# A change to a kernel

A Trainium2 kernel in raw Bass. Each change is traced through the code before it is run; then its result is given, and at the end why.

## The inputs

From the reference program:

~~~python
kernel_name = 'mk_metaformer_d1_conv_nchw256_r2_adef15'
~~~

The reference program's inputs, by name, type and shape:

~~~text
x: float32 [16, 128, 32, 32]
L0_conv_W_qkv: float32 [384, 128]
L0_conv_W_out: float32 [128, 128]
L0_conv_b_out: float32 [128]
L0_conv_g_norm: float32 [128]
L0_conv_g_out: float32 [128]
L0_ffn_gate_w: float32 [128, 8]
L0_ffn_gate_b: float32 [8]
L0_ffn_W1: float32 [8, 128, 256]
L0_ffn_b1: float32 [8, 256]
L0_ffn_W2: float32 [8, 256, 128]
L0_ffn_b2: float32 [8, 128]
~~~

## The kernel

This version passes the check below. Parts that the changes do not touch are left out, as marked.

~~~python
from contextlib import ExitStack
import concourse.bass as bass
from concourse import mybir
ALU = mybir.AluOpType
ACT = mybir.ActivationFunctionType
X_AXIS = mybir.AxisListType.X
F32 = mybir.dt.float32
BF16 = mybir.dt.bfloat16
I32 = mybir.dt.int32
P = 128
BATCH, CH, TOK = 16, 128, 1024
TILES = TOK // P
HALF = TOK // 2
HT = HALF // P
HEADS, HEAD_DIM = 4, 32
EXPERTS, HIDDEN = 8, 256
KT = HIDDEN // P
LN_C_EPS, LN_T_EPS, RMS_EPS = 1e-6, 1e-5, 1e-12
GROUPS = (2,) * 8
MAX_GROUP = max(GROUPS)
FIRST = tuple(sum(GROUPS[:g]) for g in range(len(GROUPS)))
ROWS = 256
SUB = ROWS // P
BLOCKS = tuple(2 * TOK * size // ROWS + EXPERTS - 1 for size in GROUPS)
BLOCK0 = tuple(sum(BLOCKS[:g]) for g in range(len(GROUPS)))
MAX_BLOCKS, ALL_BLOCKS = max(BLOCKS), sum(BLOCKS)
MOST = MAX_GROUP * TOK // ROWS
CAP = MAX_GROUP * TOK + ROWS
REGION = EXPERTS * CAP + (EXPERTS - 1) * ROWS
WROW = 2 * HIDDEN + KT + CH + 2
B1_COL, B2_COL = 2 * HIDDEN, 2 * HIDDEN + KT
QKV = 3 * P + 2
RING = 6
VALUES = 4
X1_RING, XF_RING, BACK_RING, YG_RING, OUT_RING = 8, 2, 3, 16, 4
PERIOD = 32
PE_SLOT = {"X0": 0, "X1": 2, "Q0": 10, "Q1": 11, "Q2": 12, "Q3": 13, "Q4": 14, "Q5": 15, "Q6": 16, "Q7": 17,
           "KT": 23.5, "KB": 26.5, "C": 33, "T0": 34.5, "T1": 36.5, "CT": 37, "M": 40.5, "F0": 45, "F1": 46.5,
           "G0": 66, "G1": 68, "L": 72, "count": 84}
BANK_OF = {"X0": 2, "X1": 2, "Q0": 2, "Q1": 3, "Q2": 2, "Q3": 3, "Q4": 2, "Q5": 3, "Q6": 2, "Q7": 3, "KT": 0, "KB": 0,
           "C": 3, "T0": 1, "T1": 3, "CT": 0, "M": 0, "F0": 0, "F1": 1, "G0": 0, "G1": 2, "L": 1, "count": 2,
           "Y0": 3, "Y1": 1}
ACT_SLOT = {"x_tok0": 1, "x_tok1": 3, "qkv": 10.5, "exp_q": 26, "exp_k": 29.5, "q_ch0": 35.75, "q_ch1": 37.75,
            "ctx_t": 39, "square0": 45.75, "square1": 47.25, "xf_ch0": 67.25, "xf_ch1": 69.25, "exp": 76.5}
DVE_SLOT = {"bn1_0": 2.5, "bn1_1": 4.5, "stats1": 6, "k_part": 20, "q_max": 22, "q_shift": 23, "k_max": 25,
            "k_shift": 28, "q_sum": 28.25, "q_norm": 31, "ctx": 35, "mix": 42.5, "ss0": 47, "ss1": 48.5,
            "norm0": 52, "norm1": 54, "x1": 56, "bn2_0": 57.5, "bn2_1": 59, "stats2": 61, "xf0": 64, "xf1": 66,
            "scores": 74, "pick": 78.5, "place": 86, "table": 88}
POOL_SLOT = {"r1": 7.5, "rms": 50, "r2": 62, "send": 90}
LOAD_X = -10
UP, DOWN = 3.75, 7.5
BLOCK_AFTER, FETCH_AFTER, ADD = 112, 10, 5
def group_of(n):
    return max(g for g in range(len(GROUPS)) if FIRST[g] <= n)
def group_of_block(q):
    return max(g for g in range(len(GROUPS)) if BLOCK0[g] <= q)
def start_slot(g):
    ready = PERIOD * (FIRST[g] + GROUPS[g] - 1) + BLOCK_AFTER
    return ready if g == 0 else max(ready, start_slot(g - 1) + PERIOD * GROUPS[g - 1])
def block_slot(q):
    g = group_of_block(q)
    return start_slot(g) + 4 * PERIOD * GROUPS[g] * (q - BLOCK0[g]) // BLOCKS[g] / 4
def fetch_slot(n, t):
    g = group_of(n)
    done = start_slot(g) + PERIOD * GROUPS[g] + FETCH_AFTER
    turn = PERIOD * -(-(done - FETCH_AFTER) // PERIOD) + FETCH_AFTER
    return turn + PERIOD * (n - FIRST[g]) + 2 * t
def join_slot(n, h):
    return fetch_slot(n, (h + 1) * HT - 1) + ADD + 1
BLOCK_SLOT = [block_slot(q) for q in range(ALL_BLOCKS)]
FETCH_SLOT = [[fetch_slot(n, t) for t in range(TILES)] for n in range(BATCH)]
JOIN_SLOT = [[join_slot(n, h) for h in range(2)] for n in range(BATCH)]
END = max(FETCH_SLOT[BATCH - 1]) + 30
def bank_order():
    uses = [(PERIOD * n + PE_SLOT[name], n, name) for n in range(BATCH) for name in PE_SLOT if name in BANK_OF]
    uses += [(JOIN_SLOT[n][h], n, f"Y{h}") for n in range(BATCH) for h in range(2)]
    return sorted(uses)
def wait(eng, sem, value):
    if value > 0:
        eng.wait_ge(sem, value)
def uses_before(q, r):
    return (q - r + RING - 1) // RING
def build(nc, x, w_qkv, w_out, b_out, g_norm, g_out, gate_w, gate_b, w1, b1, w2, b2, out):
    x_dram = x.rearrange("b c h w -> (b c) (h w)")
    out_dram = out.rearrange("b c h w -> (b c) (h w)")
    rows_in = [nc.dram_tensor(f"rows_in{i}", [REGION, CH], F32, kind="Internal").ap() for i in range(2)]
    rows_out = [nc.dram_tensor(f"rows_out{i}", [MAX_BLOCKS * ROWS, CH], F32, kind="Internal").ap() for i in range(2)]
    experts = nc.dram_tensor("experts", [EXPERTS * P, WROW], F32, kind="Internal").ap()
    with ExitStack() as ctx:
        def sb(name, shape, dt=F32):
            return ctx.enter_context(nc.sbuf_tensor(name, shape, dt))
        def sem(name):
            return ctx.enter_context(nc.semaphore(name))
        ab = ctx.enter_context(nc.psum_tensor("ab", [P, 4, HALF], F32))
        h_ps = ctx.enter_context(nc.psum_tensor("h_ps", [P, 2, HALF], F32))
        t_ps = ctx.enter_context(nc.psum_tensor("t_ps", [P, HALF], F32))
        y_ps = ctx.enter_context(nc.psum_tensor("y_ps", [P, HALF], F32))
        ident = sb("ident", [P, P])
        ones = sb("ones", [P, P])
        ones_bf = sb("ones_bf", [P, P], BF16)
        before_bf = sb("before_bf", [P, P], BF16)
        zeros = sb("zeros", [P, ROWS * CH // P])
        head_mask = sb("head_mask", [P, P])
        minus_half = sb("minus_half", [P, TILES])
        rms_eps = sb("rms_eps", [P, TILES])
        rank = sb("rank", [P, EXPERTS])
        region_i = sb("region_i", [P, EXPERTS], I32)
        region = sb("region", [P, EXPERTS])
        full_i = sb("full_i", [P, MOST], I32)
        full = sb("full", [P, MOST])
        upto_i = sb("upto_i", [P, EXPERTS, EXPERTS], I32)
        upto = sb("upto", [P, EXPERTS, EXPERTS])
        block_i = sb("block_i", [P, MAX_BLOCKS], I32)
        block_no = sb("block_no", [P, MAX_BLOCKS])
        block_row = sb("block_row", [P, MAX_BLOCKS])
        g_norm_bc = sb("g_norm_bc", [P, P])
        g_out_bc = sb("g_out_bc", [P, P])
        b_out_bc = sb("b_out_bc", [P, P])
        gate_b_bc = sb("gate_b_bc", [P, EXPERTS])
        gate_w_sb = sb("gate_w_sb", [P, EXPERTS])
        w_mean = sb("w_mean", [P, 3])
        wqkv_raw = sb("wqkv_raw", [P, 3, P])
        wqkv_c = sb("wqkv_c", [P, 3, P])
        w_out_raw = sb("w_out_raw", [P, P])
        b1_raw = sb("b1_raw", [EXPERTS * KT, P])
        b1_t = sb("b1_t", [P, EXPERTS * KT])
        wqkv_t = sb("wqkv_t", [P, 3 * P])
        w_out_t = sb("w_out_t", [P, P])
        x_sb = sb("x_sb", [P, 2, TOK])
        x_tok = sb("x_tok", [P, 2, TILES, CH])
        bn1 = sb("bn1", [P, TILES, 6])
        st1 = sb("st1", [P, 5, TILES])
        r1 = sb("r1", [P, TILES])
        qkv = sb("qkv", [P, TILES, QKV])
        q_stat = sb("q_stat", [P, 3, TILES * HEADS])
        k_part = sb("k_part", [P, P])
        k_max = sb("k_max", [P, 1])
        k_diag = sb("k_diag", [P, P])
        k_recip = sb("k_recip", [P, 1])
        ctx_d = sb("ctx_d", [P, P])
        ctx_t = sb("ctx_t", [P, P])
        mix = sb("mix", [P, 2, P])
        q_ch = sb("q_ch", [P, 2, TOK])
        square = sb("square", [P, 2, HALF])
        ss = sb("ss", [P, 2, TILES])
        r_rms = sb("r_rms", [P, TILES])
        x1_tok = sb("x1_tok", [P, X1_RING, TILES, CH])
        bn2 = sb("bn2", [P, TILES, 6])
        st2 = sb("st2", [P, 6, TILES])
        r2 = sb("r2", [P, TILES])
        xf_tok = sb("xf_tok", [P, XF_RING, TILES, CH])
        xf_ch = sb("xf_ch", [P, TOK])
        gate = sb("gate", [P, 6, TILES, EXPERTS])
# ... lines 154 to 158 left out
        start_row = sb("start_row", [P, 2, EXPERTS])
        share = sb("share", [P, X1_RING, 2, TILES])
        row_of = sb("row_of", [P, X1_RING, 2, TILES], I32)
        row_back = sb("row_back", [P, BACK_RING, MAX_GROUP, 2, TILES], I32)
        row_f = sb("row_f", [P, MAX_GROUP, 2, TILES])
        tab = sb("tab", [P, 6, EXPERTS])
        tab_m = sb("tab_m", [P, EXPERTS, MOST])
        tab_e = sb("tab_e", [P, EXPERTS, EXPERTS])
        tab_b = sb("tab_b", [P, 2, MAX_BLOCKS, EXPERTS])
        tab_s = sb("tab_s", [P, 2, MAX_BLOCKS])
        moved = sb("moved", [P, MAX_GROUP, 2, TILES, EXPERTS])
        moved_by = sb("moved_by", [P, MAX_GROUP, 2, TILES])
        plan = sb("plan", [P, 2, 2 * MAX_BLOCKS + EXPERTS], I32)
        xb = sb("xb", [P, RING, SUB, CH])
        wb = sb("wb", [P, RING, WROW])
        xt = sb("xt", [P, 2, ROWS])
        hid = sb("hid", [P, 2, KT, ROWS])
        yb = sb("yb", [P, RING, SUB, CH])
        y_rows = sb("y_rows", [P, YG_RING, 2, CH])
        out_sb = sb("out_sb", [P, OUT_RING, HALF])
        s_load_qkv, s_load_small, s_experts = sem("load_qkv"), sem("load_small"), sem("experts_in_dram")
        s_spare = sem("spare_rows_zeroed")
# ... lines 181 to 210 left out
        s_stored = [sem(f"block_stored{r}") for r in range(RING)]
        s_fetched = [sem(f"rows_fetched{r}") for r in range(YG_RING)]
        s_half, s_added = sem("first_share_added"), sem("both_shares_added")
        s_join, s_out_sb = sem("out_transposed"), sem("out_half_done")
        s_out = [sem(f"out_stored{r}") for r in range(OUT_RING)]
        ST1, ST2, GATE, PLACE, PLAN = 5, 7, 16, 5, 17
        WREADY = 4
        POOL_CONSTS = 6 + EXPERTS
        READ_OUT = {"F0": (s_y, 2, 1), "F1": (s_y, 2, 2), "X0": (s_x_tok, 2, 1), "X1": (s_x_tok, 2, 2),
                    "G0": (s_xf_ch, 2, 1), "G1": (s_xf_ch, 2, 2), "C": (s_ctx, 2, 2), "CT": (s_ctx_t, 1, 1),
                    "M": (s_mix, 1, 1), "KT": (s_k_max, 2, 1), "KB": (s_k_sub, 1, 1), "L": (s_gate, GATE, 1),
                    "count": (s_place, PLACE, 2), "T0": (s_q_ch, 2, 1), "T1": (s_q_ch, 2, 2), "Y0": (s_out_sb, 2, 1),
                    "Y1": (s_out_sb, 2, 2)}
        READ_OUT.update({f"Q{t}": (s_qkv, TILES, t + 1) for t in range(TILES)})
        order = bank_order()
        last_read = {}
        for i, (_, n, name) in enumerate(order):
            last_read[n, name] = None, 0
            for _, m, other in reversed(order[:i]):
                if BANK_OF[other] == BANK_OF[name]:
                    s, per, k = READ_OUT[other]
                    last_read[n, name] = s, m * per + k
                    break
        def all_stored(eng, blocks):
            for r in range(RING):
                eng.wait_ge(s_stored[r], 16 * uses_before(blocks, r))
        def ticks():
            first = int(LOAD_X * 4)
            for tick in range(first, int(END * 4)):
                yield tick / 4
        block = ctx.enter_context(nc.Block())
        @block.sync
        def _(sp):
            def load_x(n):
                wait(sp, s_qkv_mm, (n - 1) * TILES)
                sp.dma_start(x_sb[:, n % 2, :], x_dram[n * P:(n + 1) * P, :]).then_inc(s_x_in[n % 2], 16)
            def values(at, count, top):
                _, got = nc.values_load_multi_w_load_instructions(
                    at, engines=[mybir.EngineType.SP], min_val=0, max_val=top,
                    skip_runtime_bounds_check_because="rows and experts are counted on the chip and clamped there")
                return got
            def zero_tails(p):
                sp.wait_ge(s_plan, PLAN * (p + 1))
                wait(sp, s_bt, BLOCK0[p - 1] if p > 0 else 0)
                first = 2 * MAX_BLOCKS
                for row in values(plan[0:1, p % 2, first:first + EXPERTS], EXPERTS, EXPERTS * CAP - ROWS):
                    sp.dma_start(rows_in[p % 2][bass.ds(row, ROWS), :].rearrange("(p s) c -> p (s c)", s=SUB),
                                 zeros[:, :]).then_inc(s_zeroed, 16)
            def load_block(q, rows):
                p = group_of_block(q)
                j, r = q - BLOCK0[p], q % RING
                if j == 0:
                    for n in range(FIRST[p], FIRST[p] + GROUPS[p]):
                        sp.wait_ge(s_sent[n % 4], 256 * (n // 4 + 1))
                    sp.wait_ge(s_zeroed, 16 * EXPERTS * (p + 1))
                if q == 0:
                    sp.wait_ge(s_experts, 16 * 5)
                    sp.wait_ge(s_spare, 16 * 2 * (EXPERTS - 1))
                if j % VALUES == 0:
                    some = min(VALUES, BLOCKS[p] - j)
                    rows[0] = values(plan[0:1, p % 2, j:j + some], some, REGION - ROWS)
                    rows[1] = values(plan[0:1, p % 2, MAX_BLOCKS + j:MAX_BLOCKS + j + some], some, (EXPERTS - 1) * P)
                wait(sp, s_bt, q - RING + 1)
                sp.dma_start(xb[:, r, :, :].rearrange("p s c -> p (s c)"),
                             rows_in[p % 2][bass.ds(rows[0][j % VALUES], ROWS), :].rearrange("(p s) c -> p (s c)", s=SUB)
                             ).then_inc(s_xb[r], 16)
                wait(sp, s_yb, q - RING + 1)
                sp.dma_start(wb[:, r, 0:B2_COL + CH],
                             experts[bass.ds(rows[1][j % VALUES], P), 0:B2_COL + CH]).then_inc(s_wb[r], 16)
            def store_block(q):
                p = group_of_block(q)
                j, r = q - BLOCK0[p], q % RING
                if j == 0 and p > 0:
                    wait(sp, s_added, TILES * FIRST[p - 1])
                sp.wait_ge(s_yb, q + 1)
                sp.dma_start(rows_out[p % 2][j * ROWS:(j + 1) * ROWS, :].rearrange("(p s) c -> p (s c)", s=SUB),
                             yb[:, r, :, :].rearrange("p s c -> p (s c)")).then_inc(s_stored[r], 16)
            def store_out(n, h):
                half = 2 * n + h
                sp.wait_ge(s_out_sb, half + 1)
                sp.dma_start(out_dram[n * P:(n + 1) * P, h * HALF:(h + 1) * HALF],
                             out_sb[:, half % OUT_RING, :]).then_inc(s_out[half % OUT_RING], 16)
            def load_experts():
                for k in range(KT):
                    sp.dma_start(wide[:, :, HIDDEN + k * CH:HIDDEN + (k + 1) * CH],
                                 w2[:, k * P:(k + 1) * P, :]).then_inc(s_experts, 16)
                sp.dma_start(wide[:, :, 0:HIDDEN], w1).then_inc(s_experts, 16)
                sp.dma_start(wide[:, :, B2_COL:B2_COL + CH],
                             b2.unsqueeze(1).broadcast_to((EXPERTS, P, CH))).then_inc(s_experts, 16)
                sp.wait_ge(s_wready, WREADY)
                sp.dma_start(wide[:, :, B1_COL:B2_COL].rearrange("e p k -> p e k"),
                             b1_t[:, :].rearrange("p (e k) -> p e k", k=KT)).then_inc(s_experts, 16)
                sp.wait_ge(s_const, POOL_CONSTS)
                for i in range(2):
                    for j in range(EXPERTS - 1):
                        spare = rows_in[i][EXPERTS * CAP + j * ROWS:EXPERTS * CAP + (j + 1) * ROWS, :]
                        sp.dma_start(spare.rearrange("(p s) c -> p (s c)", s=SUB), zeros[:, :]).then_inc(s_spare, 16)
            wide = experts.rearrange("(e p) w -> e p w", p=P)
            load_x(0)
            sp.dma_start(wqkv_raw[:, :, :], w_qkv.rearrange("(j o) c -> o j c", j=3)).then_inc(s_load_qkv, 16)
            sp.dma_start(g_norm_bc[:, :], g_norm.partition_broadcast(P)).then_inc(s_load_qkv, 16)
            load_x(1)
            load_experts()
            rows = {}
            for g in ticks():
                for n in range(2, BATCH):
                    if g == PERIOD * n + LOAD_X:
                        load_x(n)
                for p in range(len(GROUPS)):
                    if g == PERIOD * (FIRST[p] + GROUPS[p] - 1) + DVE_SLOT["table"] + 3:
                        zero_tails(p)
                for q in range(ALL_BLOCKS):
                    if g == BLOCK_SLOT[q] - 4:
                        load_block(q, rows)
                    if g == BLOCK_SLOT[q] + DOWN + 3:
                        store_block(q)
                for n in range(BATCH):
                    for h in range(2):
                        if g == JOIN_SLOT[n][h] + 2.5:
                            store_out(n, h)
            for r in range(OUT_RING):
                sp.wait_ge(s_out[r], 16 * (2 * BATCH // OUT_RING))
        @block.gpsimd
        def _(pool):
            pool.memset(ident[:, :], 0.0).then_inc(s_ident, 1)
            pool.memset(ones[:, :], 1.0).then_inc(s_const, 1)
            pool.memset(minus_half[:, :], -0.5).then_inc(s_const, 1)
            pool.memset(rms_eps[:, :], RMS_EPS).then_inc(s_const, 1)
            pool.memset(ones_bf[:, :], 1.0).then_inc(s_const, 1)
            pool.memset(zeros[:, :], 0.0).then_inc(s_const, 1)
            pool.memset(qkv[:, :, 3 * P:QKV], 1.0).then_inc(s_const, 1)
            for e in range(EXPERTS):
                pool.memset(rank[:, e:e + 1], float(EXPERTS - e)).then_inc(s_const, 1)
            pool.memset(before_bf[:, :], 1.0).then_inc(s_before, 1)
            pool.wait_ge(s_ident, 1)
            pool.affine_select(out=ident[:, :], in_=ident[:, :], compare_op=ALU.not_equal, fill=1.0,
                               base=0, pattern=[[-1, P]], channel_multiplier=1).then_inc(s_ident, 1)
            pool.wait_ge(s_before, 1)
            pool.affine_select(out=before_bf[:, :], in_=before_bf[:, :], compare_op=ALU.is_gt, fill=0.0,
                               base=0, pattern=[[1, P]], channel_multiplier=-1).then_inc(s_before, 1)
            pool.iota(region_i[:, :], pattern=[[CAP, EXPERTS]], base=0, channel_multiplier=0).then_inc(s_index, 1)
            pool.iota(full_i[:, :], pattern=[[ROWS, MOST]], base=0, channel_multiplier=0).then_inc(s_index, 1)
            pool.iota(upto_i[:, :, :], pattern=[[1, EXPERTS], [-1, EXPERTS]], base=0,
                      channel_multiplier=0).then_inc(s_index, 1)
            pool.iota(block_i[:, :], pattern=[[1, MAX_BLOCKS]], base=0, channel_multiplier=0).then_inc(s_index, 1)
            def power(n, s):
                if s == POOL_SLOT["r1"]:
                    wait(pool, s_qkv, n * TILES)
                    pool.wait_ge(s_st1, n * ST1 + ST1)
                    pool.tensor_tensor(r1[:, :], st1[:, 4, :], minus_half[:, :], ALU.pow).then_inc(s_r1, 1)
                if s == POOL_SLOT["rms"]:
                    wait(pool, s_y, n * 2)
                    pool.wait_ge(s_ss, n * 2 + 2)
                    pool.tensor_tensor(ss[:, 1, :], ss[:, 0, :], rms_eps[:, :], ALU.add).then_inc(s_rms, 1)
                    pool.wait_ge(s_rms, n * 2 + 1)
                    pool.tensor_tensor(r_rms[:, :], ss[:, 1, :], minus_half[:, :], ALU.pow).then_inc(s_rms, 1)
                if s == POOL_SLOT["r2"]:
                    wait(pool, s_xf, n * 2)
                    pool.wait_ge(s_st2, n * ST2 + ST2)
                    pool.tensor_tensor(r2[:, :], st2[:, 3, :], minus_half[:, :], ALU.pow).then_inc(s_r2, 1)
            def send(n, i):
                t, k = i // 2, i % 2
                if i == 0:
                    pool.wait_ge(s_xf, n * 2 + 2)
                    pool.wait_ge(s_place, PLACE * (n + 1))
                    g = group_of(n)
                    wait(pool, s_bt, BLOCK0[g - 1] if g > 0 else 0)
                pool.indirect_dma_start(
                    out=rows_in[group_of(n) % 2],
                    out_offset=bass.IndirectOffsetOnAxis(ap=row_of[:, n % X1_RING, k, t:t + 1], axis=0),
                    in_=xf_tok[:, n % XF_RING, t, :], in_offset=None).then_inc(s_sent[n % 4], 16)
            def fetch(n, i):
                t, k, p = i // 2, i % 2, group_of(n)
                r = (n * TILES + t) % YG_RING
                if i == 0:
                    pool.wait_ge(s_back, p + 1)
                    all_stored(pool, BLOCK0[p] + BLOCKS[p])
                if k == 0:
                    wait(pool, s_added, n * TILES + t + 1 - YG_RING)
                pool.indirect_dma_start(
                    out=y_rows[:, r, k, :], out_offset=None, in_=rows_out[p % 2][0:BLOCKS[p] * ROWS, :],
                    in_offset=bass.IndirectOffsetOnAxis(
                        ap=row_back[:, p % BACK_RING, n - FIRST[p], k, t:t + 1], axis=0)
                ).then_inc(s_fetched[r], 16)
            pool.wait_ge(s_const, POOL_CONSTS)
            for g in ticks():
                for n in range(BATCH):
                    power(n, g - PERIOD * n)
                    for i in range(2 * TILES):
                        if g == PERIOD * n + POOL_SLOT["send"] + i:
                            send(n, i)
                        if g == FETCH_SLOT[n][0] + i:
                            fetch(n, i)
        @block.scalar
        def _(act):
            act.dma_start(w_out_raw[:, :], w_out).then_inc(s_load_small, 16)
            act.dma_start(g_out_bc[:, :], g_out.partition_broadcast(P)).then_inc(s_load_small, 16)
            act.dma_start(b_out_bc[:, :], b_out.partition_broadcast(P)).then_inc(s_load_small, 16)
            act.dma_start(gate_b_bc[:, :], gate_b.partition_broadcast(P)).then_inc(s_load_small, 16)
            act.dma_start(gate_w_sb[:, :], gate_w).then_inc(s_load_small, 16)
            act.dma_start(b1_raw[:, :], b1.rearrange("e (k p) -> (e k) p", p=P)).then_inc(s_load_small, 16)
            def attention(n, s):
                for h in [h for h in range(2) if s == ACT_SLOT[f"x_tok{h}"]]:
                    if h == 0:
                        wait(act, s_x1, n - 1)
                    act.wait_ge(s_x_tr, n * 2 + h + 1)
                    act.activation(x_tok[:, n % 2, h * HT:(h + 1) * HT, :].rearrange("p t c -> p (t c)"),
                                   ab[:, BANK_OF[f"X{h}"], :], ACT.Copy).then_inc(s_x_tok, 1)
                for t in [t for t in range(TILES) if s == ACT_SLOT["qkv"] + t]:
                    if t == 0:
                        act.wait_ge(s_r1, n + 1)
                        act.wait_ge(s_const, POOL_CONSTS)
                        wait(act, s_c_mm, n)
                        wait(act, s_q_tr, n * 2)
                    act.wait_ge(s_qkv_mm, n * TILES + t + 1)
                    act.activation(qkv[:, t, 0:3 * P], ab[:, BANK_OF[f"Q{t}"], 0:3 * P], ACT.Copy,
                                   scale=r1[:, t:t + 1]).then_inc(s_qkv, 1)
                if s == ACT_SLOT["exp_q"]:
                    act.wait_ge(s_q_sub, n + 1)
                    act.activation(qkv[:, :, 0:P], qkv[:, :, 0:P], ACT.Exp).then_inc(s_exp_q, 1)
                if s == ACT_SLOT["exp_k"]:
                    act.wait_ge(s_k_sub, n + 1)
                    act.activation(qkv[:, :, P:2 * P], qkv[:, :, P:2 * P], ACT.Exp).then_inc(s_exp_k, 1)
                for h in [h for h in range(2) if s == ACT_SLOT[f"q_ch{h}"]]:
                    act.wait_ge(s_q_tr, n * 2 + h + 1)
                    if h == 0:
                        wait(act, s_fin, (n - 1) * 2)
                    act.activation(q_ch[:, n % 2, h * HALF:(h + 1) * HALF], ab[:, BANK_OF[f"T{h}"], :],
                                   ACT.Copy).then_inc(s_q_ch, 1)
                if s == ACT_SLOT["ctx_t"]:
                    act.wait_ge(s_ct_mm, n + 1)
                    wait(act, s_m_mm, n)
                    act.activation(ctx_t[:, :], ab[:, BANK_OF["CT"], 0:P], ACT.Copy).then_inc(s_ctx_t, 1)
                for h in [h for h in range(2) if s == ACT_SLOT[f"square{h}"]]:
                    wait(act, s_ss, (n - 1) * 2 + h + 1)
                    act.wait_ge(s_fin, n * 2 + h + 1)
                    act.activation(square[:, h, :], ab[:, BANK_OF[f"F{h}"], :], ACT.Square).then_inc(s_square, 1)
                for h in [h for h in range(2) if s == ACT_SLOT[f"xf_ch{h}"]]:
                    act.wait_ge(s_g_tr, n * 2 + h + 1)
                    if h == 0:
                        wait(act, s_lg_mm, n)
                    act.activation(xf_ch[:, h * HALF:(h + 1) * HALF], ab[:, BANK_OF[f"G{h}"], :],
                                   ACT.Copy).then_inc(s_xf_ch, 1)
                if s == ACT_SLOT["exp"]:
                    act.wait_ge(s_gate, n * GATE + 3)
                    act.activation(gate[:, 2, :, :], gate[:, 1, :, :], ACT.Exp).then_inc(s_gate_exp, 1)
            def take_xt(q):
                act.wait_ge(s_bt, q + 1)
                wait(act, s_up, q - 1)
                act.activation(xt[:, q % 2, :], t_ps[:, 0:ROWS], ACT.Copy).then_inc(s_xt, 1)
            def gelu(q, k):
                act.wait_ge(s_up, q + 1)
                if k == 0:
                    wait(act, s_down, q - 1)
                act.activation(hid[:, q % 2, k, :], h_ps[:, q % 2, k * ROWS:(k + 1) * ROWS], ACT.Gelu,
                               bias=wb[:, q % RING, B1_COL + k:B1_COL + k + 1]).then_inc(s_gelu, 1)
            def take_out(n, h):
                half = 2 * n + h
                r = half % OUT_RING
                act.wait_ge(s_join, half + 1)
                wait(act, s_out[r], 16 * (half // OUT_RING))
                act.activation(out_sb[:, r, :], ab[:, BANK_OF[f"Y{h}"], :], ACT.Copy).then_inc(s_out_sb, 1)
            for g in ticks():
# ... lines 474 to 486 left out
        def _(dve):
            def then(ins, sem, value):
                ins.then_inc(sem, 1)
                dve.wait_ge(sem, value)
# ... lines 491 to 502 left out
            then(dve.tensor_reduce(w_mean[:, :], wqkv_c[:, :, :], X_AXIS, ALU.add), s_wqkv, 2)
            then(dve.tensor_scalar(w_mean[:, :], w_mean[:, :], 1.0 / CH, None, ALU.mult), s_wqkv, 3)
            for j in range(3):
                dve.tensor_scalar(wqkv_raw[:, j, :], wqkv_c[:, j, :], w_mean[:, j:j + 1], None,
                                  ALU.subtract).then_inc(s_wqkv, 1)
            dve.wait_ge(s_wtr, 1)
            dve.tensor_copy(wqkv_t[:, :], h_ps[:, 0, 0:3 * P]).then_inc(s_wqkv, 1)
            dve.wait_ge(s_load_small, 16 * 6)
            dve.tensor_scalar(g_out_bc[:, :], g_out_bc[:, :], float(CH) ** 0.5, None, ALU.mult).then_inc(s_wready, 1)
            dve.tensor_scalar(b_out_bc[:, :], b_out_bc[:, :], 1.0 / HEADS, None, ALU.mult).then_inc(s_wready, 1)
            dve.wait_ge(s_wtr, 2)
            dve.tensor_copy(w_out_t[:, :], h_ps[:, 1, 0:P]).then_inc(s_wready, 1)
# ... lines 515 to 517 left out
            dve.tensor_copy(full[:, :], full_i[:, :]).then_inc(s_index, 1)
            dve.tensor_scalar(upto[:, :, :], upto_i[:, :, :], 0.0, None, ALU.is_ge).then_inc(s_index, 1)
            dve.tensor_copy(block_no[:, :], block_i[:, :]).then_inc(s_index, 1)
            dve.tensor_scalar(block_row[:, :], block_i[:, :], float(ROWS), None, ALU.mult).then_inc(s_index, 1)
            dve.wait_ge(s_index, consts + 5)
            dve.wait_ge(s_wready, WREADY)
            def per_head(k):
                return q_stat[:, k, :].rearrange("p (t h) -> p t h", h=HEADS)
            def over_dims(k):
                return per_head(k).unsqueeze(3).broadcast_to((P, TILES, HEADS, HEAD_DIM))
            q_heads = qkv[:, :, 0:P].rearrange("p t (h d) -> p t h d", d=HEAD_DIM)
            def attention(n, s):
# ... lines 530 to 550 left out
                if s == DVE_SLOT["k_max"]:
                    dve.wait_ge(s_kt_mm, n + 1)
                    then(dve.tensor_reduce(k_max[:, :], ab[:, BANK_OF["KT"], 0:P], X_AXIS, ALU.max), s_k_max, n * 2 + 1)
                    wait(dve, s_kb_mm, n)
                    dve.tensor_scalar(k_diag[:, :], ident[:, :], k_max[:, 0:1], None, ALU.mult).then_inc(s_k_max, 1)
                if s == DVE_SLOT["k_shift"]:
                    dve.wait_ge(s_kb_mm, n + 1)
# ... lines 558 to 579 left out
                for h in [h for h in range(2) if s == DVE_SLOT[f"ss{h}"]]:
# ... lines 581 to 583 left out
                    dve.tensor_reduce(ss[:, 0, h * HT:(h + 1) * HT],
                                      square[:, h, :].rearrange("p (t c) -> p t c", c=CH),
                                      X_AXIS, ALU.add).then_inc(s_ss, 1)
                for h in [h for h in range(2) if s == DVE_SLOT[f"norm{h}"]]:
                    if h == 0:
                        dve.wait_ge(s_rms, n * 2 + 2)
                        wait(dve, s_join, (n - X1_RING + 1) * 2)
                    bank = ab[:, BANK_OF[f"F{h}"], :]
                    for k in range(HT):
                        t = h * HT + k
                        last = dve.scalar_tensor_tensor(
                            out=x1_tok[:, n % X1_RING, t, :], in0=bank[:, k * P:(k + 1) * P],
                            scalar=r_rms[:, t:t + 1], in1=g_out_bc[:, :], op0=ALU.mult, op1=ALU.mult)
                    last.then_inc(s_y, 1)
                x1 = x1_tok[:, n % X1_RING, :, :]
                if s == DVE_SLOT["x1"]:
                    dve.wait_ge(s_y, n * 2 + 2)
# ... lines 601 to 612 left out
                for h in [h for h in range(2) if s == DVE_SLOT[f"xf{h}"]]:
                    if h == 0:
                        dve.wait_ge(s_r2, n + 1)
                        wait(dve, s_g_tr, (n - XF_RING + 1) * 2)
                        if n >= XF_RING:
                            dve.wait_ge(s_sent[(n - XF_RING) % 4], 256 * ((n - XF_RING) // 4 + 1))
                    for t in range(h * HT, (h + 1) * HT):
                        last = dve.tensor_scalar(xf_tok[:, n % XF_RING, t, :], x1[:, t, :], st2[:, 5, t:t + 1],
                                                 r2[:, t:t + 1], ALU.subtract, ALU.mult)
                    last.then_inc(s_xf, 1)
# ... lines 623 to 626 left out
                if s == DVE_SLOT["place"]:
                    find_rows(n)
                if s == DVE_SLOT["table"] and n + 1 in FIRST + (BATCH,):
                    make_plan(group_of(n))
            def stats1(base):
                mean_e, m2_e, mean_o, m2_o = (bn1[:, :, k] for k in (1, 2, 4, 5))
                dve.tensor_tensor(st1[:, 0, :], mean_e, mean_o, ALU.subtract)
                then(dve.tensor_tensor(st1[:, 1, :], m2_e, m2_o, ALU.add), s_st1, base + 2)
                dve.tensor_scalar(st1[:, 3, :], st1[:, 1, :], 1.0 / CH, RMS_EPS * LN_C_EPS / CH, ALU.mult, ALU.add)
                then(dve.scalar_tensor_tensor(out=st1[:, 2, :], in0=st1[:, 0, :], scalar=0.25, in1=st1[:, 0, :],
                                              op0=ALU.mult, op1=ALU.mult), s_st1, base + 3)
                then(dve.tensor_tensor(st1[:, 2, :], st1[:, 2, :], st1[:, 3, :], ALU.add), s_st1, base + 4)
                dve.tensor_scalar(st1[:, 4, :], st1[:, 2, :], 1.0 + RMS_EPS / CH, None, ALU.mult).then_inc(s_st1, 1)
            def stats2(base):
                mean_e, m2_e, mean_o, m2_o = (bn2[:, :, k] for k in (1, 2, 4, 5))
                then(dve.tensor_tensor(st2[:, 0, :], mean_e, mean_o, ALU.subtract), s_st2, base + 2)
                then(dve.tensor_tensor(st2[:, 4, :], mean_e, mean_o, ALU.add), s_st2, base + 3)
                then(dve.tensor_tensor(st2[:, 1, :], m2_e, m2_o, ALU.add), s_st2, base + 4)
                dve.tensor_scalar(st2[:, 5, :], st2[:, 4, :], 0.5, None, ALU.mult)
                dve.tensor_scalar(st2[:, 1, :], st2[:, 1, :], 1.0 / CH, LN_T_EPS, ALU.mult, ALU.add).then_inc(s_st2, 1)
                then(dve.scalar_tensor_tensor(out=st2[:, 2, :], in0=st2[:, 0, :], scalar=0.25, in1=st2[:, 0, :],
                                              op0=ALU.mult, op1=ALU.mult), s_st2, base + 6)
                dve.tensor_tensor(st2[:, 3, :], st2[:, 1, :], st2[:, 2, :], ALU.add).then_inc(s_st2, 1)
# ... lines 650 to 652 left out
            def over_experts(stat):
                return stat.unsqueeze(2).broadcast_to((P, TILES, EXPERTS))
            def scores(n):
                dve.wait_ge(s_lg_mm, n + 1)
                base, first_of = n * GATE, pick[:, n - FIRST[group_of(n)], 0, :, :]
                then(dve.tensor_tensor(logits, ab[:, BANK_OF["L"], 0:TILES * EXPERTS].rearrange("p (t e) -> p t e", e=EXPERTS),
                                       gate_b_bc[:, :].unsqueeze(1).broadcast_to((P, TILES, EXPERTS)), ALU.add),
# ... lines 660 to 667 left out
            def choose(n):
                base, r, i = n * GATE, n % X1_RING, n - FIRST[group_of(n)]
                first_of, second_of = pick[:, i, 0, :, :], pick[:, i, 1, :, :]
                dve.wait_ge(s_gate_exp, n + 1)
                wait(dve, s_added, (n - X1_RING + 1) * TILES)
                dve.tensor_reduce(total, exps, X_AXIS, ALU.add).then_inc(s_gate, 1)
                then(dve.scalar_tensor_tensor(out=rest, in0=first_of, scalar=-2.0, in1=exps, op0=ALU.mult,
# ... lines 675 to 684 left out
            def find_rows(n):
                base, i = n * PLACE, n - FIRST[group_of(n)]
                counts = ab[:, BANK_OF["count"], 0:(TILES + 1) * EXPERTS].rearrange("p (t e) -> p t e", e=EXPERTS)
                start = region[:, :] if i == 0 else start_row[:, (n - 1) % 2, :]
# ... lines 689 to 696 left out
                then(dve.tensor_reduce(row_f[:, i, :, :], placed[:, :, :, :], X_AXIS, ALU.add), s_place, base + 4)
                dve.tensor_copy(row_of[:, n % X1_RING, :, :], row_f[:, i, :, :]).then_inc(s_place, 1)
            def make_plan(p):
                size, blocks, last = GROUPS[p], BLOCKS[p], FIRST[p] + GROUPS[p] - 1
                base, ends = p * PLAN, start_row[:, last % 2, :]
                counts, blocks_of, upto_sum, gap, shift = (tab[:, i, :] for i in range(5))
                last_rows = plan[:, p % 2, 2 * MAX_BLOCKS:]
                dve.wait_ge(s_place, PLACE * (last + 1))
                if p >= 2:
# ... lines 706 to 712 left out
                then(dve.tensor_reduce(blocks_of, tab_m[:, :, :], X_AXIS, ALU.add), s_plan, base + 4)
                dve.tensor_scalar(gap, blocks_of, -float(ROWS), float(CAP), ALU.mult, ALU.add).then_inc(s_plan, 1)
                then(dve.tensor_tensor(tab_e[:, :, :], upto[:, :, :],
                                       blocks_of.unsqueeze(1).broadcast_to((P, EXPERTS, EXPERTS)), ALU.mult),
# ... lines 717 to 724 left out
                then(dve.tensor_reduce(tab_s[:, 1, 0:blocks], tab_b[:, 1, 0:blocks, :], X_AXIS, ALU.add), s_plan, base + 11)
                dve.tensor_scalar(plan[:, p % 2, MAX_BLOCKS:MAX_BLOCKS + blocks], tab_s[:, 0, 0:blocks], float(EXPERTS - 1), float(P),
                                  ALU.min, ALU.mult).then_inc(s_plan, 1)
                dve.tensor_tensor(plan[:, p % 2, 0:blocks], tab_s[:, 1, 0:blocks], block_row[:, 0:blocks],
                                  ALU.add).then_inc(s_plan, 1)
                then(dve.tensor_tensor(shift, upto_sum, blocks_of, ALU.subtract), s_plan, base + 14)
                then(dve.scalar_tensor_tensor(out=shift, in0=shift, scalar=float(ROWS), in1=region[:, :], op0=ALU.mult,
                                              op1=ALU.subtract), s_plan, base + 15)
                flat = "p i k t e -> p (i k t) e"
# ... lines 734 to 738 left out
                dve.wait_ge(s_plan, base + PLAN)
                wait(dve, s_added, FIRST[p - BACK_RING + 1] * TILES if p >= BACK_RING else 0)
                dve.tensor_tensor(row_back[:, p % BACK_RING, 0:size, :, :].rearrange("p i k t -> p (i k t)"),
                                  moved_by[:, 0:size, :, :].rearrange("p i k t -> p (i k t)"),
                                  row_f[:, 0:size, :, :].rearrange("p i k t -> p (i k t)"), ALU.add).then_inc(s_back, 1)
            def take_y(q):
                dve.wait_ge(s_down, q + 1)
                wait(dve, s_stored[q % RING], 16 * (q // RING))
                dve.tensor_tensor(yb[:, q % RING, :, :], y_ps[:, 0:ROWS].rearrange("p (s c) -> p s c", c=CH),
                                  wb[:, q % RING, B2_COL:B2_COL + CH].unsqueeze(1).broadcast_to((P, SUB, CH)),
                                  ALU.add).then_inc(s_yb, 1)
            def add_rows(n, t):
                k = n * TILES + t
                r, acc = k % YG_RING, x1_tok[:, n % X1_RING, t, :]
                dve.wait_ge(s_fetched[r], 32 * (k // YG_RING + 1))
                then(dve.scalar_tensor_tensor(out=acc, in0=y_rows[:, r, 0, :], scalar=share[:, n % X1_RING, 0, t:t + 1],
                                              in1=acc, op0=ALU.mult, op1=ALU.add), s_half, k + 1)
                dve.scalar_tensor_tensor(out=acc, in0=y_rows[:, r, 1, :], scalar=share[:, n % X1_RING, 1, t:t + 1],
                                         in1=acc, op0=ALU.mult, op1=ALU.add).then_inc(s_added, 1)
            for g in ticks():
                for n in range(BATCH):
# ... lines 760 to 768 left out
        def _(pe):
            def claim(n, name):
                s, count = last_read[n, name]
                if s is not None:
                    wait(pe, s, count)
                return ab[:, BANK_OF[name], :]
            def turn(n, name, src, done):
                bank = claim(n, name)
                for k in range(HT):
                    last = pe.transpose(bank[:, k * P:(k + 1) * P], src(k), ident[:, :])
                last.then_inc(done, 1)
            def attention(n, s):
                for h in [h for h in range(2) if s == PE_SLOT[f"X{h}"]]:
                    if h == 0:
                        pe.wait_ge(s_x_in[n % 2], 16 * (n // 2 + 1))
                    if h == 0 and n == 0:
                        pe.wait_ge(s_ident, 2)
                    turn(n, f"X{h}", lambda k: x_sb[:, n % 2, (h * HT + k) * P:(h * HT + k + 1) * P], s_x_tr)
# ... lines 787 to 825 left out
                for h in [h for h in range(2) if s == PE_SLOT[f"G{h}"]]:
                    pe.wait_ge(s_xf, n * 2 + h + 1)
                    turn(n, f"G{h}", lambda k: xf_tok[:, n % XF_RING, h * HT + k, :], s_g_tr)
                if s == PE_SLOT["L"]:
                    pe.wait_ge(s_xf_ch, n * 2 + 2)
# ... lines 831 to 849 left out
            def turn_block(q):
                r = q % RING
                pe.wait_ge(s_xb[r], 16 * (q // RING + 1))
                wait(pe, s_xt, q)
                for i in range(SUB):
                    last = pe.transpose(t_ps[:, i * P:(i + 1) * P], xb[:, r, i, :], ident[:, :])
                last.then_inc(s_bt, 1)
            def up(q):
                r = q % RING
                pe.wait_ge(s_wb[r], 16 * (q // RING + 1))
                pe.wait_ge(s_xt, q + 1)
                wait(pe, s_gelu, (q - 1) * KT)
                for k in range(KT):
                    last = pe.matmul(h_ps[:, q % 2, k * ROWS:(k + 1) * ROWS], wb[:, r, k * P:(k + 1) * P],
                                     xt[:, q % 2, :], start=True, stop=True)
                last.then_inc(s_up, 1)
            def down(q):
                r = q % RING
                pe.wait_ge(s_gelu, (q + 1) * KT)
                wait(pe, s_yb, q)
                for i in range(SUB):
                    for k in range(KT):
                        last = pe.matmul(y_ps[:, i * P:(i + 1) * P], hid[:, q % 2, k, i * P:(i + 1) * P],
                                         wb[:, r, HIDDEN + k * CH:HIDDEN + (k + 1) * CH], start=k == 0,
                                         stop=k == KT - 1)
                last.then_inc(s_down, 1)
            def join(n, h):
                pe.wait_ge(s_added, n * TILES + (h + 1) * HT)
                turn(n, f"Y{h}", lambda k: x1_tok[:, n % X1_RING, h * HT + k, :], s_join)
            def prepare_weights():
                pe.wait_ge(s_wqkv, 6)
                pe.wait_ge(s_ident, 2)
                pe.wait_ge(s_const, POOL_CONSTS)
                for j in range(3):
                    last = pe.transpose(h_ps[:, 0, j * P:(j + 1) * P], wqkv_raw[:, j, :], ident[:, :])
                last.then_inc(s_wtr, 1)
                pe.wait_ge(s_load_small, 16 * 6)
                pe.transpose(h_ps[:, 1, 0:P], w_out_raw[:, :], ident[:, :])
                n_b1 = EXPERTS * KT
                pe.transpose(h_ps[:, 1, P:P + n_b1], b1_raw[:, :], ident[0:n_b1, 0:n_b1]).then_inc(s_wtr, 1)
# ... lines 890 to 904 left out
_INS = ['x', 'L0_conv_W_qkv', 'L0_conv_W_out', 'L0_conv_b_out', 'L0_conv_g_norm', 'L0_conv_g_out',
        'L0_ffn_gate_w', 'L0_ffn_gate_b', 'L0_ffn_W1', 'L0_ffn_b1', 'L0_ffn_W2', 'L0_ffn_b2']
_OUTS = [((16, 128, 32, 32), 'float32')]
def kernel(**inputs):
# ... lines 909 to 914 left out
    for name in _INS:
        a = _np.ascontiguousarray(inputs[name])
        arrays[f"in_{name}_dram"] = a
        args.append(nc.dram_tensor(f"in_{name}_dram", a.shape, _mybir.dt.from_np(a.dtype), kind="ExternalInput").ap())
    for i, (shape, dtype) in enumerate(_OUTS):
        dt = _mybir.dt.from_np(_np.dtype(dtype))
        args.append(nc.dram_tensor(f"out_{i}_dram", shape, dt, kind="ExternalOutput").ap())
# ... lines 922 to 926 left out
~~~

## The check

Each version is built for the chip and then run in the instruction-level simulator with its race detector on. The run must end, and the outputs must be finite and agree with the reference within bounds. A version can fail by a data race, a semaphore race, a deadlock, NaN or inf, wrong values, a read of memory that it has not written, or a refusal by the build. The simulator fills memory that was never written with NaN and refuses most reads of bytes that still belong to an earlier tile.

## Change 1, to the kernel above

~~~diff
--- before.py
+++ after.py
@@ -16,7 +16,7 @@
 EXPERTS, HIDDEN = 8, 256
 KT = HIDDEN // P
 LN_C_EPS, LN_T_EPS, RMS_EPS = 1e-6, 1e-5, 1e-12
-GROUPS = (2,) * 8
+GROUPS = (2, 4, 4, 4, 2)
 MAX_GROUP = max(GROUPS)
 FIRST = tuple(sum(GROUPS[:g]) for g in range(len(GROUPS)))
 ROWS = 256
@@ -32,7 +32,7 @@
 QKV = 3 * P + 2
 RING = 6
 VALUES = 4
-X1_RING, XF_RING, BACK_RING, YG_RING, OUT_RING = 8, 2, 3, 16, 4
+X1_RING, XF_RING, BACK_RING, YG_RING, OUT_RING = 12, 2, 3, 16, 4
 PERIOD = 32
 PE_SLOT = {"X0": 0, "X1": 2, "Q0": 10, "Q1": 11, "Q2": 12, "Q3": 13, "Q4": 14, "Q5": 15, "Q6": 16, "Q7": 17,
            "KT": 23.5, "KB": 26.5, "C": 33, "T0": 34.5, "T1": 36.5, "CT": 37, "M": 40.5, "F0": 45, "F1": 46.5,
~~~

### Trace

1. The diff has two hunks.
   - `GROUPS` goes from eight groups of 2 to `(2, 4, 4, 4, 2)`. This resizes `MAX_GROUP`, `FIRST`, `BLOCKS`, `BLOCK0`, `MOST`, `CAP`, `REGION`, the plan and row tables, and every slot of the schedule.
   - `X1_RING` goes from 8 to 12. This touches `x1_tok`, `share`, `row_of` and the waits on `s_join` and `s_added` that use it.

2. Constants. `FIRST` = (0,2,6,10,14), `BLOCKS` = (23,39,39,39,23), `BLOCK0` = (0,23,62,101,140) and `ALL_BLOCKS` = 163. `MOST` = 16, `CAP` = 4352 and `REGION` = 36608. All row numbers stay below 2^24, so fp32 arithmetic keeps them exact.

3. Does SBUF still hold it? `x1_tok` is 12*8*128*4 = 49152 bytes per partition. The printed tensors add up to 188368 bytes, with `qkv` 12352, `wb` 15456 and `y_rows` 16384 among them. The usable size in the Trainium skill's page on SBUF is about 208 KiB, or 212992 bytes. About 24 KB is left for the declarations on lines 154 to 158, which are left out. Nothing printed points to an overflow.

4. Is the x1 ring reused too early? `wait(dve, s_join, (n - X1_RING + 1) * 2)` gives 2 for n=12, so image 0 is joined first. For n=15 it gives 8, so image 3 is joined. The joins of images 0 to 3 start near slots 248, 280, 440 and 472, while norms 12 to 15 sit at 436, 468, 500 and 532. Closed, with no cycle.

5. Are the `rows_in` buffers safe across unequal groups? `send` for image 6 (group 2) waits for `s_bt` >= 23, the end of group 0's reads. Image 10 waits for 62 and image 14 for 101. Those are the last readers of the same parity. Sends 10 and 14 sit at slots 410 and 538, after block phases that end at 400 and 528. The four `s_sent` semaphores are also kept apart: `xf(n)` waits for image n-2's sends, so image n-4's count is complete before image n adds to it.

6. Schedule. `start_slot` is 144, 272, 400, 528, then max(592, 528+128) = 656. The phases end at 208, 400, 528, 656 and 720.

7. Do stores and plans wait on later work? `store_block(101)` at about 538.5 waits for `s_added` >= 48, and image 5's adds run to about 541. `take_y(107)`, which needs that store, comes near 555. `store_block(140)` waits for 80, and image 9's adds end near 669, before `take_y(146)`. `make_plan(4)` at 568 waits for `FIRST[2] * TILES` = 48, already reached. No cycle appears here.

8. Fetch slots, from `turn = PERIOD * -(-(done - FETCH_AFTER) // PERIOD) + FETCH_AFTER`:
   - Group 0: 234, 266.
   - Group 1: 426, 458, 490, 522.
   - Group 2: 554, 586, 618, 650.
   - Group 3: end 656 rounds to 672, so 682, 714, 746, 778.
   - Group 4: end 720 rounds to 736, so 746, 778.
   
   Images 12 and 14 both begin at 746, and 13 and 15 both at 778.

9. Does that overlap matter on the Pool queue? At tick 746 the loop over n emits `fetch(12, 0)` and then `fetch(14, 0)`. At 747 it emits `fetch(12, 1)` and then `fetch(14, 1)`. For (12, t=0), r = 96 % 16 = 0. For (14, t=0), r = 112 % 16 = 0, the same `y_rows` slot.

10. Waits inside `fetch(14, 0)`: `s_back` >= 5 and all 163 blocks stored, which can both be met. Then `wait(pool, s_added, n * TILES + t + 1 - YG_RING)` asks for 112 + 0 + 1 - 16 = 97.

11. Who can supply 97? Images 0 to 11 give 96. The next add is (12, 0), behind `dve.wait_ge(s_fetched[r], 32 * (k // YG_RING + 1))`, which is `s_fetched[0]` >= 32*7 = 224. Slots r=0 before it served images 0, 2, 4, 6, 8 and 10, giving 192. `fetch(12, 0)` adds 16 for 208. The other 16 come from `fetch(12, 1)`, which sits behind the blocked wait on Pool.

12. Could another add raise `s_added`? Lines 760 to 768, the DVE dispatch, are left out, but any tile of 12 to 15 needs two fetches, and only one of (12, 0) has been issued. `s_added` stays at 96 whatever the order. Pool waits for DVE and DVE waits for Pool. The stores need neither of these two waits, so the stall does not depend on timing.

13. Forecast: the earlier groups run through with their rings and buffers ordered. The two-image last group then shares fetch slots with the tail of the four-image group before it, and Pool stops at `s_added` >= 97. That cycle is certain on every schedule, and no earlier fault was found in the printed lines. A hang is expected.

Verdict before the run: it deadlocks (chance of passing: 3 in 100).

### Result

The version deadlocked.

~~~text
DeadlockException: Deadlock detected!
simulate(): machine quiescent with 17 timeline(s) still parked — deadlock:
  core 0 I-10972: parked on SemWait { wait: SyncWait { sync_type: semaphore, id: 185, ant_name: Some("rows_fetched0"), wait_mode: sem_ge_imm, wait_value: Some(224), wait_reg: None }, receive_overhead_ns: 7 }
  core 0 I-15406: parked on SemWait { wait: SyncWait { sync_type: semaphore, id: 202, ant_name: Some("both_shares_added"), wait_mode: sem_ge_imm, wait_value: Some(100), wait_reg: None }, receive_overhead_ns: 12 }
  core 0 I-3479: parked on SemWait { wait: SyncWait { sync_type: semaphore, id: 204, ant_name: Some("out_half_done"), wait_mode: sem_ge_imm, wait_value: Some(25), wait_reg: None }, receive_overhead_ns: 0 }
[cut]
~~~

## Trying a fix

Steps 8 to 11 found this. "rows_fetched0" at 224 is DVE at step 11's wait. The wait for 100 on "both_shares_added" is `join(12, 0)`, and 25 on "out_half_done" is `store_out(12, 0)`, both downstream. Pool's 97 is not in the part shown; the message is cut.

~~~diff
--- before.py
+++ after.py
@@ -61,9 +61,11 @@
     g = group_of_block(q)
     return start_slot(g) + 4 * PERIOD * GROUPS[g] * (q - BLOCK0[g]) // BLOCKS[g] / 4
+def fetch_turn(g):
+    done = start_slot(g) + PERIOD * GROUPS[g] + FETCH_AFTER
+    turn = PERIOD * -(-(done - FETCH_AFTER) // PERIOD) + FETCH_AFTER
+    return turn if g == 0 else max(turn, fetch_turn(g - 1) + PERIOD * GROUPS[g - 1])
 def fetch_slot(n, t):
     g = group_of(n)
-    done = start_slot(g) + PERIOD * GROUPS[g] + FETCH_AFTER
-    turn = PERIOD * -(-(done - FETCH_AFTER) // PERIOD) + FETCH_AFTER
-    return turn + PERIOD * (n - FIRST[g]) + 2 * t
+    return fetch_turn(g) + PERIOD * (n - FIRST[g]) + 2 * t
 def join_slot(n, h):
     return fetch_slot(n, (h + 1) * HT - 1) + ADD + 1
~~~

Group 4 moves from 746 to max(746, 682 + 128) = 810, so images 14 and 15 fetch at 810 and 842, after image 13 at 778. Groups 0 to 3 keep their slots. `JOIN_SLOT`, the bank order and `END` follow from `fetch_slot`, and no memory is added. The left-out dispatch likely uses the same tables. The main risk is a race or a wrong value in the larger groups that the hang concealed; a pass is likely. Chance of passing: 88 in 100.

The patched version passed the check.

By the new slots groups 3 and 4 no longer interleave on Pool, and the run ends and shows no second fault in the simulator; the patched version was not run on a chip. The patch cures the cycle and keeps both hunks of the change. It gives up the overlap of group 4's fetches with those of images 12 and 13, and `END` moves from 822 to 886. That the left-out dispatch uses the same tables was a guess.

## Why change 1 failed

An in-order instruction stream cannot pass its own unmet wait, so a ring wait must not be issued ahead of the work on the same queue that has to satisfy it. The rule comes from the code.

Before the change, equal groups of 2 started 64 slots apart and took 64 slots to fetch, so images fetched at 234, 266, 298 and so on, one after another. Nothing in `fetch_slot` itself kept the groups apart.

The wait on Pool can never be met, so a chip should hang too; the Trainium skill's page on debugging hangs names unsatisfiable waits as one usual cause. This was not run on a chip.

The trace in hindsight. Step 1 overstates one thing: `GROUPS` moves the block, fetch and join slots and the group-end slots of the plan, but not the per-image slots such as those in `PE_SLOT`. Steps 8 to 11 decided it, and their numbers recount. The printed SBUF total of 188368 bytes recounts exactly, and the version reached simulation, so the space doubt in step 3, which rested on left-out declarations, is settled for the build. Step 12 noted the left-out DVE dispatch but did not depend on it. The ring, buffer and plan orders in steps 4, 5 and 7 recount correctly. The failing run stopped before images 12 to 15 were joined; the patched version ran to the end with the larger groups and the ring of 12 in place, and its output agreed with the reference within the check's bounds.

To carry over. When group sizes in a slot-driven schedule become uneven, compute the fetch slots of every image of adjacent groups. If an image of the later group starts at or before the slot of any image of the earlier group (here 14 at 746, with 12 at 746 and 13 at 778), check whether the later image's ring wait is issued ahead of the earlier image's remaining fetches on the same queue.
